# Regrouping the steady-state loops of the sync, tensor, scalar and vector engines from single tiles to pairs of tiles, with the mix lead reduced from three tiles to two

A Trainium2 kernel in raw Bass, reviewed for correctness before it was run.

## The reference

~~~python
import numpy as np
import jax
import jax.numpy as jnp
def _softmax(x, axis=-1):
    return jax.nn.softmax(x, axis=axis)
def _gelu(x):
    return jax.nn.gelu(x, approximate=True)
def _silu(x):
    return jax.nn.silu(x)
def _sigmoid(x):
    return jax.nn.sigmoid(x)
def _layernorm(x, axis=-1, eps=1e-05):
    m = jnp.mean(x, axis=axis, keepdims=True)
    v = jnp.var(x, axis=axis, keepdims=True)
    return (x - m) / jnp.sqrt(v + eps)
def _scatter_add(tgt, idx, src, axis=0):
    return tgt.at[idx].add(src)
def _segment_sum(src, seg, n):
    return jax.ops.segment_sum(src, seg, n)
kernel_name = 'mk_adaln_ffn_d1_seqx_r4_6cd185'
def setup_inputs(seed: int=0):
    np.random.seed(seed)
    _w = jnp.asarray
    def _rec_inputs():
        import jax
        import jax.numpy as jnp
        _rk = jax.random.key(seed)
        x = -7.109e-05 + 0.9999 * jax.random.normal(jax.random.fold_in(_rk, 1), (64, 64, 1024), jnp.float32)
        _lenS = 64 - jax.random.randint(jax.random.fold_in(_rk, 7), (64,), 0, max(1, 64 // 4) + 1, jnp.int32)
        _lenS2 = 64 - jax.random.randint(jax.random.fold_in(_rk, 8), (64,), 0, max(1, 64 // 4) + 1, jnp.int32)
        itok_B_0_15 = jax.random.randint(jax.random.fold_in(_rk, 11), (64,), 0, 16, jnp.int32)
        return (x, itok_B_0_15)
    x, itok_B_0_15 = _rec_inputs()
    def _L0_cond_setup():
        import jax, jax.numpy as jnp
        import numpy as np
        NUM_CONDITIONS = 16
        IN_CH = 64
        OUT_CH = 64
        B = 64
        T = 1024
        key = jax.random.key(seed)
        k_x, k_w, k_c = jax.random.split(key, 3)
        x = jax.random.normal(k_x, (B, IN_CH, T), dtype=jnp.float32)
        bound = float(np.sqrt(6.0 / IN_CH))
        weights = jax.random.uniform(k_w, (NUM_CONDITIONS, IN_CH, OUT_CH), dtype=jnp.float32, minval=-bound, maxval=bound)
        condition = jax.random.randint(k_c, (B,), 0, NUM_CONDITIONS, dtype=jnp.int64)
        return {'x': x, 'weights': weights, 'condition': condition}
    _L0_cond_all = _L0_cond_setup()
    _L0_cond_in = {k: v for k, v in _L0_cond_all.items() if k in ('weights',)}
    del _L0_cond_all
    def _L0_ffn_setup():
        import jax, jax.numpy as jnp
        import numpy as np
        IN_FEATURES = 1024
        def _dequantize(qweight, scale, zero_point):
            N, K_packed = qweight.shape
            groups = K_packed // 3
            p = qweight.reshape(N, groups, 3)
            v0 = p[:, :, 0] & 63
            v1 = p[:, :, 0] >> 6 & 63
            v2 = p[:, :, 1] & 63
            v3 = p[:, :, 2] & 63
            unpacked = jnp.stack([v0, v1, v2, v3], axis=2).reshape(N, groups * 4)
            unpacked = unpacked[:, :IN_FEATURES]
            return (unpacked.astype(jnp.float32) - zero_point) * scale
        key = jax.random.key(seed)
        k1, k2, k3, k4, k5 = jax.random.split(key, 5)
        x = jax.random.normal(k1, (8, 512, 1024), dtype=jnp.float32)
        qweight = jax.random.randint(k2, (1024, 768), 0, 1024, dtype=jnp.int32)
        weight_scale = jax.random.uniform(k3, (1024, 1), dtype=jnp.float32) * 0.02 + 0.001
        weight_zero_point = jax.random.uniform(k4, (1024, 1), dtype=jnp.float32) * 63.0
        bias = jax.random.normal(k5, (1024,), dtype=jnp.float32)
        return {'x': x, 'qweight': qweight, 'weight_scale': weight_scale, 'weight_zero_point': weight_zero_point, 'bias': bias}
    _L0_ffn_all = _L0_ffn_setup()
    _L0_ffn_in = {k: v for k, v in _L0_ffn_all.items() if k in ('qweight', 'weight_scale', 'weight_zero_point', 'bias')}
    del _L0_ffn_all
    return {'x': x, 'itok_B_0_15': itok_B_0_15, 'L0_cond_weights': _L0_cond_in['weights'], 'L0_ffn_qweight': _L0_ffn_in['qweight'], 'L0_ffn_weight_scale': _L0_ffn_in['weight_scale'], 'L0_ffn_weight_zero_point': _L0_ffn_in['weight_zero_point'], 'L0_ffn_bias': _L0_ffn_in['bias']}
def reference(x, itok_B_0_15, L0_cond_weights, L0_ffn_qweight, L0_ffn_weight_scale, L0_ffn_weight_zero_point, L0_ffn_bias):
    import jax
    import jax.numpy as jnp
    def _L0_cond_ref(x, weights, condition):
        import jax, jax.numpy as jnp
        import numpy as np
        NUM_CONDITIONS = 16
        IN_CH = 64
        OUT_CH = 64
        B = 64
        T = 1024
        W = weights[condition]
        return jnp.einsum('bct,bcd->bdt', x, W)
    def _L0_ffn_ref(x, qweight, weight_scale, weight_zero_point, bias):
        import jax, jax.numpy as jnp
        import numpy as np
        IN_FEATURES = 1024
        def _dequantize(qweight, scale, zero_point):
            N, K_packed = qweight.shape
            groups = K_packed // 3
            p = qweight.reshape(N, groups, 3)
            v0 = p[:, :, 0] & 63
            v1 = p[:, :, 0] >> 6 & 63
            v2 = p[:, :, 1] & 63
            v3 = p[:, :, 2] & 63
            unpacked = jnp.stack([v0, v1, v2, v3], axis=2).reshape(N, groups * 4)
            unpacked = unpacked[:, :IN_FEATURES]
            return (unpacked.astype(jnp.float32) - zero_point) * scale
        w = _dequantize(qweight, weight_scale, weight_zero_point)
        return jnp.einsum('bsk,nk->bsn', x, w) + bias
    x = x + _L0_ffn_ref(_L0_cond_ref(x, L0_cond_weights, itok_B_0_15), L0_ffn_qweight, L0_ffn_weight_scale, L0_ffn_weight_zero_point, L0_ffn_bias)
    return x
_drawn_inputs = setup_inputs
def setup_inputs(seed=0):
    import zlib
    import numpy as np
    out = dict(_drawn_inputs(seed))
    spreads = {}
    factors = {}
    for name, (base, spread) in spreads.items():
        noise = np.random.default_rng([zlib.crc32(name.encode()), seed]).standard_normal(out[name].shape)
        drawn = base * np.exp(spread * noise) if base else spread * noise
        out[name] = jnp.asarray(drawn.astype(out[name].dtype))
    for name, factor in factors.items():
        out[name] = (out[name] * factor).astype(out[name].dtype)
    return out
~~~

## The kernel before

This version passed the check below.

~~~python
from contextlib import ExitStack
import concourse.bass as bass
from concourse import mybir
ALU = mybir.AluOpType
ACT = mybir.ActivationFunctionType
F32 = mybir.dt.float32
F32R = mybir.dt.float32r
BF16 = mybir.dt.bfloat16
I32 = mybir.dt.int32
I16 = mybir.dt.int16
P = 128
WARMUP = 9
QCENTER = 32.0
QMASK = 63
QBITS = 6
def adaln_ffn(nc: bass.Bass, x, cond, weights, qweight, scale, zero, bias, out):
    B, C, K = x.shape
    NCOND, _, S = weights.shape
    N, KP = qweight.shape
    assert C == S == P // 2 and N == K
    G = KP // 3
    KT = K // P
    NT = N // P
    H = 2
    NH = N // H
    TILES = B // 2
    RING = 4
    LEAD = 3
    LOADLEAD = LEAD + RING
    TRIPS = TILES // RING
    assert TILES % RING == 0
    x_rows = x.rearrange("b c k -> (b c) k")
    out_rows = out.rearrange("b s n -> (b s) n")
    with ExitStack() as ctx:
        def sb(name, shape, dt):
            return ctx.enter_context(nc.sbuf_tensor(name, shape, dt))
        def psum(name, shape, dt):
            return ctx.enter_context(nc.psum_tensor(name, shape, dt))
        def sem(name):
            return ctx.enter_context(nc.semaphore(name))
        ids = sb("ids", [1, B], I32)
        x_sb = sb("x_sb", [P, RING, K], F32)
        w_sb = sb("w_sb", [P, RING, P], F32)
        y_hi = sb("y_hi", [P, RING, KT, P], F32R)
        y_lo = sb("y_lo", [P, RING, KT, P], F32R)
        qT = sb("qT", [P, KT, N], F32R)
        q_raw = sb("q_raw", [P, NT, KP], I32)
        q_int = sb("q_int", [P, 4, G, 4], I16)
        ident = sb("ident", [P, P], BF16)
        scale_bc = sb("scale_bc", [P, N], F32)
        bias_bc = sb("bias_bc", [P, N], F32)
        zs_bc = sb("zs_bc", [P, N], F32)
        xsum = sb("xsum", [P, RING], F32)
        ysum = sb("ysum", [P, RING], F32)
        warm = sb("warm", [P, 512], BF16)
        junk = sb("junk", [P, K], BF16)
        resid = sb("resid", [P, RING, N], F32)
        o_sb = sb("o_sb", [P, 2, N], F32)
        y_ps = psum("y_ps", [P, 2, 2, KT, S], F32)
        o_ps = psum("o_ps", [P, H, NH], F32)
        ysum_ps = psum("ysum_ps", [P, 512], F32)
        qt_ps = psum("qt_ps", [P, KT, P], BF16)
        qt_banks = [qt_ps[:, :, :], o_ps[:, 1, :].bitcast(BF16).rearrange("p (t n) -> p t n", t=KT)]
        last_pieces = [(o_ps[:, 1, 0:NH // 2], NH, NH // 2),
                       (y_ps[:, 0, 0, :, :].rearrange("p t r -> p (t r)")[:, 0:NH // 2], NH + NH // 2, NH // 2)]
        ids_loaded = sem("ids_loaded")
        x_loaded = [sem(f"x_loaded{s}") for s in range(RING)]
        w_loaded = [sem(f"w_loaded{s}") for s in range(RING)]
        q_loaded = [sem(f"q_loaded{n}") for n in range(NT)]
        scale_loaded = sem("scale_loaded")
        zero_loaded = sem("zero_loaded")
        bias_loaded = sem("bias_loaded")
        w_zeroed = sem("w_zeroed")
        blank_ready = sem("blank_ready")
        ident_ready = sem("ident_ready")
        zs_part = sem("zs_part")
        q_part = sem("q_part")
        qt_ps_ready = sem("qt_ps_ready")
        qt_ready = sem("qt_ready")
        warm_ready = sem("warm_ready")
        y_ps_ready = sem("y_ps_ready")
        y_hi_ready = sem("y_hi_ready")
        y_lo_ready = sem("y_lo_ready")
        xsum_ready = sem("xsum_ready")
        ysum_ps_ready = sem("ysum_ps_ready")
        ysum_ready = sem("ysum_ready")
        xbias_ready = sem("xbias_ready")
        resid_ready = sem("resid_ready")
        o_ps_ready = [sem(f"o_ps_ready{h}") for h in range(H)]
        scaled = [sem(f"scaled{h}") for h in range(H)]
        o_ready = [sem(f"o_ready{h}") for h in range(H)]
        o_stored = [[sem(f"o_stored{h}_{s}") for s in range(2)] for h in range(H)]
        block = ctx.enter_context(nc.Block())
        def x_arrived(eng, j, i):
            eng.wait_ge(x_loaded[j % RING], (i + j // RING + 1) * 16)
        def load_q(eng, n):
            eng.dma_start(q_raw[:, n, :], qweight[n * P:(n + 1) * P, :]).then_inc(q_loaded[n], 16)
        @block.sync
        def _(sp):
            def load_x(j, i):
                t = i * RING + j
                sp.dma_start(x_sb[:, j % RING, :],
                             x_rows[bass.ds(t * P, P), :]).then_inc(x_loaded[j % RING], 16)
            def load_w(j, i):
                t = i * RING + j
                picked = [sp.value_load(ids[0:1, bass.ds(t * 2 + half, 1)], min_val=0, max_val=NCOND - 1)
                          for half in range(2)]
                for half in range(2):
                    rows = slice(half * S, (half + 1) * S)
                    sp.dma_start(w_sb[rows, j % RING, rows],
                                 weights[bass.ds(picked[half], 1), :, :].rearrange("a c s -> (a c) s")
                                 ).then_inc(w_loaded[j % RING], 16)
            def reload(j, i):
                old = i * RING + j - RING + 1
                sp.wait_ge(y_ps_ready, old * 2)
                sp.wait_ge(ysum_ps_ready, old)
                sp.wait_ge(xsum_ready, old)
                sp.wait_ge(xbias_ready, old)
                load_x(j, i)
                load_w(j, i)
            def store(j, i, h):
                t = i * RING + j
                sp.wait_ge(o_ready[h], t + 1)
                sp.dma_start(out_rows[bass.ds(t * P, P), h * NH:(h + 1) * NH],
                             o_sb[:, j % 2, h * NH:(h + 1) * NH]).then_inc(o_stored[h][j % 2], 16)
            def store_last():
                t = TILES - 1
                store(t % RING, t // RING, 0)
                for n, (_, col, width) in enumerate(last_pieces):
                    sp.wait_ge(o_ready[1], t + 1 + n)
                    sp.dma_start(out_rows[t * P:(t + 1) * P, col:col + width],
                                 o_sb[:, t % 2, col:col + width]).then_inc(o_stored[1][t % 2], 16)
            def load_row(dst, src, s):
                sp.dma_start(dst[:], src.partition_broadcast(P)).then_inc(s, 16)
            sp.dma_start(ids[:], cond.rearrange("(a b) -> a b", a=1)).then_inc(ids_loaded, 16)
            load_x(0, 0)
            sp.wait_ge(ids_loaded, 16)
            sp.wait_ge(w_zeroed, 1)
            load_w(0, 0)
            load_q(sp, 2)
            load_q(sp, 3)
            load_x(1, 0)
            load_w(1, 0)
            load_row(scale_bc, scale.rearrange("n a -> (n a)"), scale_loaded)
            for n in range(4, NT):
                load_q(sp, n)
            load_x(2, 0)
            load_w(2, 0)
            load_row(zs_bc, zero.rearrange("n a -> (n a)"), zero_loaded)
            load_row(bias_bc, bias, bias_loaded)
            load_x(3, 0)
            load_w(3, 0)
            reload(4, 0)
            store(0, 0, 0)
            reload(5, 0)
            store(1, 0, 0)
            store(0, 0, 1)
            reload(6, 0)
            store(2, 0, 0)
            reload(7, 0)
            store(1, 0, 1)
            reload(8, 0)
            store(2, 0, 1)
            reload(9, 0)
            def step(j, i, loads=True):
                if loads:
                    reload(j + LOADLEAD, i)
                for h in range(H):
                    store(j, i, h)
            step(3, 0)
            with sp.Fori(1, TRIPS - 2) as i:
                for j in range(RING):
                    step(j, i)
            for t in range(TILES - 2 * RING, TILES - 1):
                step(t % RING, t // RING, loads=t + LOADLEAD < TILES)
            store_last()
            for h in range(H):
                for s in range(2):
                    stores = TILES // 2 + (len(last_pieces) - 1) * (h == 1 and s == (TILES - 1) % 2)
                    sp.wait_ge(o_stored[h][s], 16 * stores)
        @block.tensor
        def _(pe):
            def wait_mix(j, i):
                t = i * RING + j
                x_arrived(pe, j, i)
                pe.wait_ge(w_loaded[j % RING], (i + j // RING + 1) * 32)
                if not isinstance(t, int) or t >= 2:
                    pe.wait_ge(y_lo_ready, (t - 1) * 2)
            def mix(j, i):
                slot = j % RING
                Q = P // 2
                for kt in range(KT):
                    for part in range(2):
                        for half in range(2):
                            rows = slice(half * C, (half + 1) * C)
                            k0 = kt * P + part * Q
                            last = nc.tensor.matmul(y_ps[part * Q:(part + 1) * Q, j % 2, half, kt, :],
                                                    x_sb[rows, slot, k0:k0 + Q], w_sb[rows, slot, rows],
                                                    start=True, stop=True)
                            if kt == KT - 1 and part == 1:
                                last.then_inc(y_ps_ready, 1)
            def sum_y(j, i):
                t = i * RING + j
                slot = j % RING
                pe.wait_ge(w_loaded[slot], (i + j // RING + 1) * 32)
                pe.wait_ge(xsum_ready, t + 1)
                if not isinstance(t, int) or t >= 1:
                    pe.wait_ge(ysum_ready, t)
                nc.tensor.matmul(ysum_ps[:, slot:slot + 1], w_sb[:, slot, :], xsum[:, slot:slot + 1],
                                 start=True, stop=True).then_inc(ysum_ps_ready, 1)
            q_cols = q_int[:, :, :, :].rearrange("p n g j -> p n (g j)").bitcast(BF16)
            def transpose_q(n):
                pe.wait_ge(q_part, 3 * (n + 1))
                if n >= 2:
                    pe.wait_ge(qt_ready, n - 1)
                for kt in range(KT):
                    last = nc.tensor.transpose(qt_banks[n % 2][:, kt, :], q_cols[:, n % 4, kt * P:(kt + 1) * P],
                                               ident[:])
                last.then_inc(qt_ps_ready, 1)
            def wait_linear(j, i, h):
                t = i * RING + j
                if h == 0:
                    pe.wait_ge(y_lo_ready, t * 2 + 2)
                if not isinstance(t, int) or t >= 1:
                    pe.wait_ge(scaled[h], t)
            def linear(j, i, h):
                wait_linear(j, i, h)
                products(o_ps[:, h, :], h * NH, NH, j % RING).then_inc(o_ps_ready[h], 1)
            def products(bank, col, width, slot, kts=range(KT)):
                for kt in kts:
                    for part in (y_hi, y_lo):
                        last = nc.tensor.matmul(bank, part[:, slot, kt, :], qT[:, kt, col:col + width],
                                                start=(kt == 0 and part is y_hi),
                                                stop=(kt == KT - 1 and part is y_lo))
                return last
            def step(j, i, mixes=True):
                if mixes:
                    wait_mix(j + LEAD, i)
                    sum_y(j + LEAD, i)
                    mix(j + LEAD, i)
                for h in range(H):
                    linear(j, i, h)
            def keep_warm(times):
                for _ in range(times):
                    nc.tensor.matmul(ysum_ps[:], warm[:, 0:P], warm[:], start=True, stop=True)
            pe.wait_ge(warm_ready, 1)
            keep_warm(WARMUP)
            pe.wait_ge(ident_ready, 1)
            transpose_q(0)
            keep_warm(2)
            transpose_q(1)
            wait_mix(0, 0)
            mix(0, 0)
            sum_y(0, 0)
            transpose_q(2)
            transpose_q(3)
            pe.wait_ge(qt_ready, 2)
            wait_linear(0, 0, 0)
            products(o_ps[:, 0, 0:2 * P], 0, 2 * P, 0)
            wait_mix(1, 0)
            mix(1, 0)
            pe.wait_ge(qt_ready, 4)
            products(o_ps[:, 0, 2 * P:NH], 2 * P, NH - 2 * P, 0).then_inc(o_ps_ready[0], 1)
            transpose_q(4)
            wait_linear(1, 0, 0)
            products(o_ps[:, 0, :], 0, NH, 1, range(KT // 2))
            transpose_q(5)
            products(o_ps[:, 0, :], 0, NH, 1, range(KT // 2, KT)).then_inc(o_ps_ready[0], 1)
            sum_y(1, 0)
            transpose_q(6)
            transpose_q(7)
            wait_mix(2, 0)
            mix(2, 0)
            pe.wait_ge(qt_ready, NT)
            linear(0, 0, 1)
            sum_y(2, 0)
            linear(2, 0, 0)
            wait_mix(3, 0)
            mix(3, 0)
            sum_y(3, 0)
            linear(1, 0, 1)
            wait_mix(4, 0)
            mix(4, 0)
            sum_y(4, 0)
            linear(2, 0, 1)
            wait_mix(5, 0)
            mix(5, 0)
            sum_y(5, 0)
            wait_mix(6, 0)
            mix(6, 0)
            sum_y(6, 0)
            for h in range(H):
                linear(3, 0, h)
            with pe.Fori(1, TRIPS - 1) as i:
                for j in range(RING):
                    step(j, i)
            for j in range(RING - 1):
                step(j, TRIPS - 1, mixes=j + LEAD < RING)
            linear(RING - 1, TRIPS - 1, 0)
            pe.wait_ge(scaled[1], TILES - 1)
            for bank, col, width in last_pieces:
                products(bank, col, width, RING - 1).then_inc(o_ps_ready[1], 1)
        @block.scalar
        def _(act):
            def sum_x(j, i):
                x_arrived(act, j, i)
                if not isinstance(i, int) or i * RING + j >= RING:
                    act.wait_ge(ysum_ps_ready, i * RING + j - RING + 1)
                nc.scalar.activation(junk[:], x_sb[:, j % RING, :], ACT.Copy,
                                     accum_out=xsum[:, j % RING:j % RING + 1]).then_inc(xsum_ready, 1)
            def high(j, i):
                t = i * RING + j
                for half in range(2):
                    act.wait_ge(y_ps_ready, t * 2 + half + 1)
                    cols = slice(half * S, (half + 1) * S)
                    nc.scalar.activation(y_hi[:, j % RING, :, cols], y_ps[:, j % 2, half, :, :],
                                         ACT.Copy).then_inc(y_hi_ready, 1)
            def copy_ysum(j, i):
                t = i * RING + j
                act.wait_ge(ysum_ps_ready, t + 1)
                if not isinstance(t, int) or t >= RING:
                    act.wait_ge(resid_ready, t - RING + 1)
                slot = j % RING
                nc.scalar.activation(ysum[:, slot:slot + 1], ysum_ps[:, slot:slot + 1],
                                     ACT.Copy).then_inc(ysum_ready, 1)
            def place_q(n):
                act.wait_ge(qt_ps_ready, n + 1)
                nc.scalar.activation(qT[:, :, n * P:(n + 1) * P], qt_banks[n % 2].bitcast(I16), ACT.Copy,
                                     bias=-QCENTER).then_inc(qt_ready, 1)
            load_q(act, 0)
            load_q(act, 1)
            sum_x(0, 0)
            place_q(0)
            high(0, 0)
            place_q(1)
            copy_ysum(0, 0)
            place_q(2)
            place_q(3)
            high(1, 0)
            sum_x(1, 0)
            place_q(4)
            place_q(5)
            copy_ysum(1, 0)
            sum_x(2, 0)
            place_q(6)
            place_q(7)
            high(2, 0)
            act.wait_ge(zero_loaded, 16)
            nc.scalar.activation(zs_bc[:], zs_bc[:], ACT.Copy, bias=QCENTER, scale=-1.0).then_inc(zs_part, 1)
            copy_ysum(2, 0)
            sum_x(3, 0)
            high(3, 0)
            copy_ysum(3, 0)
            sum_x(4, 0)
            def step(j, i, highs=True, sums=True):
                if highs:
                    high(j + LEAD, i)
                    copy_ysum(j + LEAD, i)
                if sums:
                    sum_x(j + LEAD + 1, i)
            for j in range(1, RING):
                step(j, 0)
            with act.Fori(1, TRIPS - 1) as i:
                for j in range(RING):
                    step(j, i)
            step(0, TRIPS - 1, sums=False)
        @block.vector
        def _(dve):
            def unpack_q(n):
                dve.wait_ge(q_loaded[n], 16)
                words = q_raw[:, n, :].bitcast(I16).rearrange("p (g w e) -> p g w e", w=3, e=2)
                to = q_int[:, n % 4, :, :]
                if n >= 4:
                    dve.wait_ge(qt_ps_ready, n - 3)
                nc.vector.tensor_scalar(to[:, :, 0], words[:, :, 0, 0], QMASK, None,
                                        ALU.bitwise_and).then_inc(q_part, 1)
                nc.vector.tensor_scalar(to[:, :, 1], words[:, :, 0, 0], QBITS, QMASK,
                                        ALU.logical_shift_right, ALU.bitwise_and).then_inc(q_part, 1)
                nc.vector.tensor_scalar(to[:, :, 2:4], words[:, :, 1:3, 0], QMASK, None,
                                        ALU.bitwise_and).then_inc(q_part, 1)
            def low(j, i):
                t = i * RING + j
                for half in range(2):
                    dve.wait_ge(y_hi_ready, t * 2 + half + 1)
                    cols = slice(half * S, (half + 1) * S)
                    nc.vector.tensor_tensor(y_lo[:, j % RING, :, cols], y_ps[:, j % 2, half, :, :],
                                            y_hi[:, j % RING, :, cols].bitcast(F32),
                                            ALU.subtract).then_inc(y_lo_ready, 1)
            def residual(j, i):
                t = i * RING + j
                dve.wait_ge(xbias_ready, t + 1)
                dve.wait_ge(ysum_ready, t + 1)
                nc.vector.scalar_tensor_tensor(resid[:, j % RING, :], zs_bc[:], ysum[:, j % RING:j % RING + 1],
                                               resid[:, j % RING, :], ALU.mult, ALU.add).then_inc(resid_ready, 1)
            def scale_out(j, i, h):
                t = i * RING + j
                cols = slice(h * NH, (h + 1) * NH)
                dve.wait_ge(o_ps_ready[h], t + 1)
                if not isinstance(i, int):
                    dve.wait_ge(o_stored[h][j % 2], (i * (RING // 2) + j // 2) * 16)
                elif t >= 2:
                    dve.wait_ge(o_stored[h][j % 2], t // 2 * 16)
                nc.vector.tensor_tensor(o_sb[:, j % 2, cols], o_ps[:, h, :], scale_bc[:, cols],
                                        ALU.mult).then_inc(scaled[h], 1)
            def add_residual(j, i, h):
                t = i * RING + j
                cols = slice(h * NH, (h + 1) * NH)
                dve.wait_ge(scaled[h], t + 1)
                dve.wait_ge(resid_ready, t + 1)
                nc.vector.tensor_tensor(o_sb[:, j % 2, cols], o_sb[:, j % 2, cols],
                                        resid[:, j % RING, cols], ALU.add).then_inc(o_ready[h], 1)
            def finish(j, i, h):
                scale_out(j, i, h)
                add_residual(j, i, h)
            nc.vector.memset(warm[:], 0.0).then_inc(warm_ready, 1)
            for n in range(NT // 2):
                unpack_q(n)
            low(0, 0)
            unpack_q(4)
            low(1, 0)
            dve.wait_ge(scale_loaded, 16)
            scale_out(0, 0, 0)
            for n in range(5, NT):
                unpack_q(n)
            scale_out(1, 0, 0)
            low(2, 0)
            dve.wait_ge(zs_part, 1)
            nc.vector.tensor_tensor(zs_bc[:], zs_bc[:], scale_bc[:], ALU.mult).then_inc(zs_part, 1)
            dve.wait_ge(zs_part, 2)
            for j in range(2):
                residual(j, 0)
                add_residual(j, 0, 0)
            finish(0, 0, 1)
            residual(2, 0)
            finish(2, 0, 0)
            low(3, 0)
            finish(1, 0, 1)
            low(4, 0)
            finish(2, 0, 1)
            low(5, 0)
            low(6, 0)
            residual(3, 0)
            for h in range(H):
                finish(3, 0, h)
            def step(j, i, lows=True):
                if lows:
                    low(j + LEAD, i)
                residual(j, i)
                for h in range(H):
                    finish(j, i, h)
            with dve.Fori(1, TRIPS - 1) as i:
                for j in range(RING):
                    step(j, i)
            for j in range(RING - 1):
                step(j, TRIPS - 1, lows=j + LEAD < RING)
            residual(RING - 1, TRIPS - 1)
            finish(RING - 1, TRIPS - 1, 0)
            t = TILES - 1
            dve.wait_ge(o_stored[1][t % 2], t // 2 * 16)
            for n, (bank, col, width) in enumerate(last_pieces):
                cols = slice(col, col + width)
                dve.wait_ge(o_ps_ready[1], t + 1 + n)
                nc.vector.tensor_tensor(o_sb[:, t % 2, cols], bank, scale_bc[:, cols], ALU.mult).then_inc(scaled[1], 1)
                dve.wait_ge(scaled[1], t + 1 + n)
                nc.vector.tensor_tensor(o_sb[:, t % 2, cols], o_sb[:, t % 2, cols], resid[:, t % RING, cols],
                                        ALU.add).then_inc(o_ready[1], 1)
        @block.gpsimd
        def _(pool):
            nc.gpsimd.memset(w_sb[:], 0.0).then_inc(w_zeroed, 1)
            nc.gpsimd.memset(ident[:], 0.0).then_inc(blank_ready, 1)
            pool.wait_ge(blank_ready, 1)
            nc.gpsimd.affine_select(out=ident[:], in_=ident[:], compare_op=ALU.not_equal, fill=1.0, base=0,
                                    pattern=[[-1, P]], channel_multiplier=1).then_inc(ident_ready, 1)
            pool.wait_ge(bias_loaded, 16)
            def add_bias(j, i):
                x_arrived(pool, j, i)
                if not isinstance(i, int) or i * RING + j >= RING:
                    for h in range(H):
                        pool.wait_ge(o_ready[h], i * RING + j - RING + 1)
                nc.gpsimd.tensor_tensor(resid[:, j % RING, :], x_sb[:, j % RING, :], bias_bc[:],
                                        ALU.add).then_inc(xbias_ready, 1)
            for j in range(RING):
                add_bias(j, 0)
            with pool.Fori(1, TRIPS) as i:
                for j in range(RING):
                    add_bias(j, i)
_INS = ['x', 'itok_B_0_15', 'L0_cond_weights', 'L0_ffn_qweight', 'L0_ffn_weight_scale',
        'L0_ffn_weight_zero_point', 'L0_ffn_bias']
def kernel(**inputs):
    import numpy as _np
    import concourse.bacc as _bacc
    from concourse import mybir as _mybir
    from concourse.bass_utils import run_bass_kernel_spmd as _run
    nc = _bacc.Bacc("TRN2", target_bir_lowering=False, num_devices=1)
    arrays, args = {}, []
    for name in _INS:
        a = _np.ascontiguousarray(inputs[name])
        arrays[f"in_{name}_dram"] = a
        args.append(nc.dram_tensor(f"in_{name}_dram", a.shape, _mybir.dt.from_np(a.dtype), kind="ExternalInput").ap())
    args.append(nc.dram_tensor("out_0_dram", inputs["x"].shape, _mybir.dt.float32, kind="ExternalOutput").ap())
    adaln_ffn(nc, *args)
    r = _run(nc, [arrays], core_ids=[0])
    return r.results[0]["out_0_dram"]
~~~

## The change

The change makes the steady-state loops handle two tiles per step, so the tensor engine issues the sums, mixes and linear products of a pair back to back and the sync, scalar and vector engines follow the same grouping. `LEAD` drops from 3 to 2, so the pair being mixed uses both halves of the double-buffered `y_ps` while the previous pair is projected. The prologues, the load schedule and the tail are shifted to match. `junk` gets a second half so that two consecutive row sums on the scalar engine do not write the same scratch.

~~~diff
--- before.py
+++ after.py
@@ -24,9 +24,10 @@
     H = 2
     NH = N // H
     TILES = B // 2
     RING = 4
-    LEAD = 3
+    LEAD = 2
+    PAIRS = [(j, j + 1) for j in range(0, RING, 2)]
     LOADLEAD = LEAD + RING
     TRIPS = TILES // RING
     assert TILES % RING == 0
     x_rows = x.rearrange("b c k -> (b c) k")
@@ -52,9 +53,9 @@
         zs_bc = sb("zs_bc", [P, N], F32)
         xsum = sb("xsum", [P, RING], F32)
         ysum = sb("ysum", [P, RING], F32)
         warm = sb("warm", [P, 512], BF16)
-        junk = sb("junk", [P, K], BF16)
+        junk = sb("junk", [P, 2, K], BF16)
         resid = sb("resid", [P, RING, N], F32)
         o_sb = sb("o_sb", [P, 2, N], F32)
         y_ps = psum("y_ps", [P, 2, 2, KT, S], F32)
         o_ps = psum("o_ps", [P, H, NH], F32)
@@ -161,19 +162,25 @@
             store(1, 0, 1)
             reload(8, 0)
             store(2, 0, 1)
             reload(9, 0)
-            def step(j, i, loads=True):
+            def step(pair, i, loads=True):
                 if loads:
-                    reload(j + LOADLEAD, i)
-                for h in range(H):
-                    store(j, i, h)
-            step(3, 0)
+                    for j in pair:
+                        reload(j + LOADLEAD, i)
+                for j in pair:
+                    for h in range(H):
+                        store(j, i, h)
+            for h in range(H):
+                store(3, 0, h)
             with sp.Fori(1, TRIPS - 2) as i:
-                for j in range(RING):
-                    step(j, i)
-            for t in range(TILES - 2 * RING, TILES - 1):
-                step(t % RING, t // RING, loads=t + LOADLEAD < TILES)
+                for pair in PAIRS:
+                    step(pair, i)
+            step(PAIRS[0], TRIPS - 2)
+            step(PAIRS[1], TRIPS - 2, loads=False)
+            step(PAIRS[0], TRIPS - 1, loads=False)
+            for h in range(H):
+                store(2, TRIPS - 1, h)
             store_last()
             for h in range(H):
                 for s in range(2):
                     stores = TILES // 2 + (len(last_pieces) - 1) * (h == 1 and s == (TILES - 1) % 2)
@@ -232,15 +239,19 @@
                         last = nc.tensor.matmul(bank, part[:, slot, kt, :], qT[:, kt, col:col + width],
                                                 start=(kt == 0 and part is y_hi),
                                                 stop=(kt == KT - 1 and part is y_lo))
                 return last
-            def step(j, i, mixes=True):
+            def step(pair, i, mixes=True):
                 if mixes:
-                    wait_mix(j + LEAD, i)
-                    sum_y(j + LEAD, i)
-                    mix(j + LEAD, i)
-                for h in range(H):
-                    linear(j, i, h)
+                    for j in pair:
+                        wait_mix(j + LEAD, i)
+                    for j in pair:
+                        sum_y(j + LEAD, i)
+                    for j in pair:
+                        mix(j + LEAD, i)
+                for j in pair:
+                    for h in range(H):
+                        linear(j, i, h)
             def keep_warm(times):
                 for _ in range(times):
                     nc.tensor.matmul(ysum_ps[:], warm[:, 0:P], warm[:], start=True, stop=True)
             pe.wait_ge(warm_ready, 1)
@@ -285,18 +296,16 @@
             linear(2, 0, 1)
             wait_mix(5, 0)
             mix(5, 0)
             sum_y(5, 0)
-            wait_mix(6, 0)
-            mix(6, 0)
-            sum_y(6, 0)
             for h in range(H):
                 linear(3, 0, h)
             with pe.Fori(1, TRIPS - 1) as i:
-                for j in range(RING):
-                    step(j, i)
-            for j in range(RING - 1):
-                step(j, TRIPS - 1, mixes=j + LEAD < RING)
+                for pair in PAIRS:
+                    step(pair, i)
+            step(PAIRS[0], TRIPS - 1)
+            for h in range(H):
+                linear(RING - 2, TRIPS - 1, h)
             linear(RING - 1, TRIPS - 1, 0)
             pe.wait_ge(scaled[1], TILES - 1)
             for bank, col, width in last_pieces:
                 products(bank, col, width, RING - 1).then_inc(o_ps_ready[1], 1)
@@ -305,9 +314,9 @@
             def sum_x(j, i):
                 x_arrived(act, j, i)
                 if not isinstance(i, int) or i * RING + j >= RING:
                     act.wait_ge(ysum_ps_ready, i * RING + j - RING + 1)
-                nc.scalar.activation(junk[:], x_sb[:, j % RING, :], ACT.Copy,
+                nc.scalar.activation(junk[:, j % 2, :], x_sb[:, j % RING, :], ACT.Copy,
                                      accum_out=xsum[:, j % RING:j % RING + 1]).then_inc(xsum_ready, 1)
             def high(j, i):
                 t = i * RING + j
                 for half in range(2):
@@ -351,20 +360,27 @@
             sum_x(3, 0)
             high(3, 0)
             copy_ysum(3, 0)
             sum_x(4, 0)
-            def step(j, i, highs=True, sums=True):
-                if highs:
+            def step(pair, i, sums=True):
+                for j in pair:
                     high(j + LEAD, i)
+                for j in pair:
                     copy_ysum(j + LEAD, i)
                 if sums:
-                    sum_x(j + LEAD + 1, i)
-            for j in range(1, RING):
-                step(j, 0)
+                    for j in pair:
+                        sum_x(j + 2 * LEAD, i)
+            high(4, 0)
+            copy_ysum(4, 0)
+            sum_x(5, 0)
+            high(5, 0)
+            copy_ysum(5, 0)
+            for t in range(6, 8):
+                sum_x(t, 0)
             with act.Fori(1, TRIPS - 1) as i:
-                for j in range(RING):
-                    step(j, i)
-            step(0, TRIPS - 1, sums=False)
+                for pair in PAIRS:
+                    step(pair, i)
+            step(PAIRS[0], TRIPS - 1, sums=False)
         @block.vector
         def _(dve):
             def unpack_q(n):
                 dve.wait_ge(q_loaded[n], 16)
@@ -437,23 +453,26 @@
             finish(1, 0, 1)
             low(4, 0)
             finish(2, 0, 1)
             low(5, 0)
-            low(6, 0)
             residual(3, 0)
             for h in range(H):
                 finish(3, 0, h)
-            def step(j, i, lows=True):
+            def step(pair, i, lows=True):
                 if lows:
-                    low(j + LEAD, i)
-                residual(j, i)
-                for h in range(H):
-                    finish(j, i, h)
+                    for j in pair:
+                        low(j + LEAD, i)
+                for j in pair:
+                    residual(j, i)
+                    for h in range(H):
+                        finish(j, i, h)
             with dve.Fori(1, TRIPS - 1) as i:
-                for j in range(RING):
-                    step(j, i)
-            for j in range(RING - 1):
-                step(j, TRIPS - 1, lows=j + LEAD < RING)
+                for pair in PAIRS:
+                    step(pair, i)
+            step(PAIRS[0], TRIPS - 1)
+            residual(2, TRIPS - 1)
+            for h in range(H):
+                finish(2, TRIPS - 1, h)
             residual(RING - 1, TRIPS - 1)
             finish(RING - 1, TRIPS - 1, 0)
             t = TILES - 1
             dve.wait_ge(o_stored[1][t % 2], t // 2 * 16)
~~~

## The check

The check is the build for the chip, then a run in the instruction-level simulator with its race detector on. The run must end, and the outputs must be finite and agree with the reference within bounds. The ways it can end:

A. it passes
B. a data race: two accesses to the same memory (SBUF, PSUM or DRAM) that nothing orders, a PSUM bank conflict among them
C. a semaphore race: a wait that different increments can meet, or an increment or clear that is not ordered with a wait and can change what the wait sees
D. deadlock or hang: instructions wait on each other for ever, whether the build finds the cycle, the simulator stops, or the run times out
E. NaN or inf turns up in an output or on the way
F. wrong values: finite, but they differ from the reference by more than the check allows
G. a read of memory that was never written or still holds another tile's data, or an access out of bounds
H. the build refuses the kernel: no space, an operand or instruction that the hardware rules do not allow, or a check of the builder such as low-precision accumulation
I. the chip stops the program with an error

## The review, before the run

**Least trusted place: the order of `sum_y`, `mix`, `high` and `copy_ysum` inside a pair.**

The tensor step is now both `wait_mix`, then both `sum_y`, then both `mix`. The scalar step is now both `high`, then both `copy_ysum`, then both `sum_x`. The helpers keep their old waits. `sum_y` still has `pe.wait_ge(ysum_ready, t)`, so tile t's sum may start only once tiles 0..t-1 have been copied out of `ysum_ps`.

The first loop trip has i = 1 and pair (0, 1), with `LEAD` 2, so the mixed tiles are 6 and 7.

- Before the loop the scalar engine has run `copy_ysum` for tiles 0 to 5, so `ysum_ready` is 6. The tensor engine has mixed tiles 0 to 5, so `y_ps_ready` is 12.
- `wait_mix` for 6 and 7 asks `y_lo_ready` for 10 and 12. `low` for tiles 0 to 5 gives 12, so both pass.
- `sum_y` for tile 6 asks `xsum_ready` >= 7 and `ysum_ready` >= 6. Both hold, because `sum_x` for 6 and 7 is in the scalar prologue.
- `sum_y` for tile 7 asks `ysum_ready` >= 7. Only `copy_ysum` of tile 6 can supply that increment.
- On the scalar engine that copy comes after `high` of tile 6 and `high` of tile 7. The first of these waits `act.wait_ge(y_ps_ready, t * 2 + half + 1)`, which is 13.
- The thirteenth increment comes from `mix` of tile 6. On the tensor engine that stands after `sum_y` of tile 7.

The tensor engine therefore waits for the scalar engine, which waits for a mix the tensor engine has not reached. No other instruction increments `ysum_ready` or `y_ps_ready`.

The rest stalls behind this. Vector waits in `low` for `y_hi_ready` 13. Sync waits in `reload` of tile 10 for `y_ps_ready` 14. Pool waits for tile 4's `o_ready`. In the old order `mix` of a tile preceded the next tile's `sum_y`, so the cycle did not exist.

The wait is not idle protection. All columns of `ysum_ps` share one bank, and the wait keeps the matmul write off that bank while ScalarE reads it. The Trainium skill's page "PSUM — Partial Sum Buffer" makes such an overlap an error even at disjoint columns.

**Checked and found safe up to that point**
- Loads: the prologue loads tiles 0 to 9, the loop 10 to 29, and `step(PAIRS[0], TRIPS - 2)` loads 30 and 31. Each `reload` waits for the slot's previous tile.
- Stores: tiles 0 to 3, 4 to 23, 24 to 27, 28 and 29, 30, then `store_last`. Every tile appears once, so the final `o_stored` totals stay right.
- Sync prologue: `reload` of 8 and 9 needs tiles 4 and 5 mixed, and the tensor prologue does both.
- `y_ps`: tiles 6 and 7 take halves 0 and 1, freed by `low` of 4 and 5, and the two `wait_mix` calls cover that.
- `y_hi` and `y_lo`: slots 2 and 3 were read by `linear` of tiles 2 and 3, which precede `mix` of 6 and 7 in tensor order.
- `junk[:, j % 2, :]`: the next writer of a half is two tiles later. By then `copy_ysum` has waited on a `ysum_ps_ready` that follows the earlier `xsum_ready`.
- `ysum`: `copy_ysum` of 6 and 7 asks `resid_ready` for 3 and 4, and the vector prologue supplies four.
- `resid`: its gating by `o_ready` in `add_bias` is unchanged.
- Space: SBUF use is about 155 KiB per partition with the larger `junk`. PSUM is unchanged.
- Numerics, dtypes and access patterns are the same as in the passing version.

No earlier race or refused operand was found in the prologue, so the stall should be the first failure.

Chances: A 2%, B 2%, C 1%, D 93%, E 0.5%, F 0.5%, G 0.5%, H 0.5%, I 0%.

Forecast: D

## The result

The version deadlocked.

~~~text
DeadlockException: Deadlock detected!
simulate(): machine quiescent with 42 timeline(s) still parked — deadlock:
  core 0 I-1310: parked on DeviceAcquire { device: Engine { engine: PE, component: WAIT_STAGE }, role: OTHER, parts: DeviceParts { mask: 65535, mode: 0 } }
  core 0 I-1310: parked on SemWait { wait: SyncWait { sync_type: semaphore, id: 133, ant_name: Some("ysum_ready"), wait_mode: sem_ge_reg, wait_value: None, wait_reg: Some("PE_tmp_1300") }, receive_overhead_ns: 29 }
  core 0 I-1311: parked on DeviceAcquire { device: Engine { engine: PE, component: WAIT_STAGE }, role: OTHER, parts: DeviceParts { mask: 65535, mode: 0 } }
  core 0 I-1312: parked on DeviceAcquire { device: Engine { engine: PE, component: WAIT_STAGE }, role: OTHER, parts: DeviceParts { mask: 65535, mode: 0 } }
  core 0 I-1313: parked on DeviceAcquire { device: Engine { engine: PE, component: WAIT_STAGE }, role: OTHER, parts: DeviceParts { mask: 65535, mode: 0 } }
  core 0 I-1314: parked on DeviceAcquire { device: Engine { engine: PE, component: WAIT_STAGE }, role: OTHER, parts: DeviceParts { mask: 65535, mode: 0 } }
  core 0 I-1315: parked on DeviceAcquire { device: Engine { engine: PE, component: WAIT_STAGE }, role: OTHER, parts: DeviceParts { mask: 65535, mode: 0 } }
  core 0 I-1316: parked on DeviceAcquire { device: Engine { engine: PE, component: WAIT_STAGE }, role: OTHER, parts: DeviceParts { mask: 65535, mode: 0 } }
  core 0 I-1317: parked on DeviceAcquire { device: Engine { engine: PE, component: WAIT_STAGE }, role: OTHER, parts: DeviceParts { mask: 65535, mode: 0 } }
  core 0 I-1318: parked on DeviceAcquire { device: Engine { engine: PE, component: ISSUE_QUEUE }, role: OTHER, parts: DeviceParts { mask: 65535, mode: 0 } }
  core 0 I-1947: parked on SemWait { wait: SyncWait { sync_type: semaphore, id: 128, ant_name: Some("y_ps_ready"), wait_mode: sem_ge_reg, wait_value: None, wait_reg: Some("Activation_tmp_1944") }, receive_overhead_ns: 8 }
  core 0 I-1949: parked on DeviceAcquire { device: Engine { engine: Activation, component: WAIT_STAGE }, role: OTHER, parts: DeviceParts { mask: 65535, mode: 0 } }
  core 0 I-2175: parked on SemWait { wait: SyncWait { sync_type: semaphore, id: 129, ant_name: Some("y_hi_ready"), wait_mode: sem_ge_reg, wait_value: None, wait_reg: Some("DVE_tmp_2172") }, receive_overhead_ns: 7 }
  core 0 I-2177: parked on DeviceAcquire { device: Engine { engine: DVE, component: WAIT_STAGE }, role: OTHER, parts: DeviceParts { mask: 65535, mode: 0 } }
[cut]
~~~

## The repair

A later version passed the same check. Against the failing version:

~~~diff
--- before.py
+++ after.py
@@ -211,8 +211,8 @@
                 slot = j % RING
                 pe.wait_ge(w_loaded[slot], (i + j // RING + 1) * 32)
                 pe.wait_ge(xsum_ready, t + 1)
-                if not isinstance(t, int) or t >= 1:
-                    pe.wait_ge(ysum_ready, t)
+                if not isinstance(t, int) or t >= RING:
+                    pe.wait_ge(ysum_ready, t - RING + 1)
                 nc.tensor.matmul(ysum_ps[:, slot:slot + 1], w_sb[:, slot, :], xsum[:, slot:slot + 1],
                                  start=True, stop=True).then_inc(ysum_ps_ready, 1)
             q_cols = q_int[:, :, :, :].rearrange("p n g j -> p n (g j)").bitcast(BF16)
~~~

## Why

**The fault.** The regrouped tensor and scalar steps close a cycle through a wait the change left untouched; by the same count, either regrouping alone would close one. `sum_y` still holds `pe.wait_ge(ysum_ready, t)`, which asks that every earlier tile's sum has been copied out. `ysum_ready` is incremented only by `copy_ysum`.

Code order in the first loop trip, i = 1, pair (0, 1), so tiles 6 and 7 with `LEAD` 2:

- Tensor engine: `wait_mix` 6 and 7, `sum_y` 6, `sum_y` 7, `mix` 6, `mix` 7, then the linear products.
- Scalar engine: `high` 6, `high` 7, `copy_ysum` 6, `copy_ysum` 7, then two `sum_x`.

The prologues leave `ysum_ready` at 6, `y_ps_ready` at 12 and `y_lo_ready` at 12. `xsum_ready` reaches 8.

- `wait_mix` asks `y_lo_ready` for 10 and 12, and passes.
- `sum_y` of tile 6 asks `ysum_ready` >= 6, and passes.
- `sum_y` of tile 7 asks `ysum_ready` >= 7. The holder is `copy_ysum` of tile 6.
- That copy stands behind `high` of tile 6, which waits `act.wait_ge(y_ps_ready, t * 2 + half + 1)`, that is 13.
- The thirteenth increment belongs to `mix` of tile 6, which stands behind `sum_y` of tile 7.

In the old order the tensor engine ran `mix` of a tile before `sum_y` of the next, and the scalar engine ran `copy_ysum` of a tile before `high` of the next, so the copy could come.

The message agrees. PE is parked on `ysum_ready`, Activation on `y_ps_ready`, and DVE on `y_hi_ready` as a consequence. All three show `sem_ge_reg`, which fits waits whose value depends on a loop index, so loop code and not the unrolled prologue.

**The repair.** It changes only the guard and the wait, to `t >= RING` and `pe.wait_ge(ysum_ready, t - RING + 1)`. Tile 7 now asks for 4 and 6 are there. So `sum_y` 7 runs, `mix` 6 follows, and `high` 6 receives its 13. The paired order stays on the sync, tensor, scalar and vector engines, and all lines about `junk`, the stores and the prologues are the same as in the failing version.

**Cure or silence.** It is a cure. The new wait is what the reuse of a column needs: `ysum_ps[:, slot:slot + 1]` of tile t was last read by `copy_ysum` of tile t - 4, whose increment brings `ysum_ready` to t - 3.

All four columns share one bank, so the tensor engine must also stay off the bank during a scalar read. Other lines order that:

- `sum_y` of tile 8 waits `pe.wait_ge(xsum_ready, t + 1)`, that is 9. That increment is `sum_x` of tile 8, which follows `copy_ysum` of 6 and 7 in scalar order.
- `copy_ysum` of tile 6 cannot run before `sum_y` of tile 7, because `mix` of tile 6 lies between them.
- In the prologue, `sum_x` of tiles 1 to 6 each follow `copy_ysum` of the tile before, and `sum_x` of tile 7 follows `copy_ysum` of tile 5.

The repaired version passed with the race detector on.

**Not settled.** The message prints `wait_value: None`, so the numbers 7 and 13 and the trip come from counting the code. The list is cut, so the waits of sync and pool are not seen. Reordering the tensor step so that `mix` of both tiles precedes `sum_y` of the second would also break the cycle by this reasoning; not run. Moving `mix` of the first tile alone would not, because `copy_ysum` of the first tile also stands behind `high` of the second.

## On a chip

A chip would be expected to hang as well, since the cycle lies in the kernel's own semaphore waits and in-order engine streams; no chip run is shown. The Trainium skill's page "Debugging Trainium Hangs" lists an unsatisfiable set of semaphore waits among the causes of a kernel hang, and its page "TensorE: Matmul & The Clock Gate" says matmuls stay in program order, so no reordering would let the mix go first.

## The review in hindsight

The review was right in letter and in cause. The deciding step was writing out the two new code orders side by side and putting numbers to the second tile of the first pair: `ysum_ready` >= 7 against a supply of 6, with the seventh increment behind a wait for 13 on `y_ps_ready`. The PE and Activation lines of the message name those two semaphores.

One statement is too strong. The review said of the old wait that it "is not idle protection" and that it keeps the matmul write off the shared bank during the scalar read. The repair loosens that wait by three tiles and the run passes. `pe.wait_ge(xsum_ready, t + 1)`, together with the place of `sum_x` after `copy_ysum` on the scalar engine, already orders bank use between pairs. Inside a pair, the `mix` between `sum_y` and `high` does so. Following those two chains would have shown that the wait needed to cover at most the reuse of a column.

## What to carry to other kernels

When a loop is regrouped from one item to several, take every wait whose value is "all earlier items done" and check the second item of a group: its predecessor is now in the same group, and the increment may stand behind work that comes later on the waiting engine. Write both engines' new code orders side by side and count the semaphores through the first loop trip, including helper functions the change does not touch. When loosening such a wait, size it to the buffer's real reuse distance, and for PSUM also find what keeps two engines off the same bank.
